# Re-spaced attention pipeline stages (transpose, score, probabilities, values) in the step table of a fused perceiver layer

A Trainium2 kernel in raw Bass, reviewed for correctness before it was run.

## The reference

~~~python
import numpy as np
import jax
import jax.numpy as jnp
def _softmax(x, axis=-1):
    return jax.nn.softmax(x, axis=axis)
def _gelu(x):
    return jax.nn.gelu(x, approximate=True)
def _silu(x):
    return jax.nn.silu(x)
def _sigmoid(x):
    return jax.nn.sigmoid(x)
def _layernorm(x, axis=-1, eps=1e-05):
    m = jnp.mean(x, axis=axis, keepdims=True)
    v = jnp.var(x, axis=axis, keepdims=True)
    return (x - m) / jnp.sqrt(v + eps)
def _scatter_add(tgt, idx, src, axis=0):
    return tgt.at[idx].add(src)
def _segment_sum(src, seg, n):
    return jax.ops.segment_sum(src, seg, n)
kernel_name = 'mk_perceiver_d1_seqx_r8_eab2a7'
def setup_inputs(seed: int=0):
    np.random.seed(seed)
    _w = jnp.asarray
    def _rec_inputs():
        import jax
        import jax.numpy as jnp
        _rk = jax.random.key(seed)
        x = -7.109e-05 + 0.9999 * jax.random.normal(jax.random.fold_in(_rk, 1), (1, 128, 512), jnp.float32)
        _lenS = 128 - jax.random.randint(jax.random.fold_in(_rk, 7), (1,), 0, max(1, 128 // 4) + 1, jnp.int32)
        _lenS2 = 2048 - jax.random.randint(jax.random.fold_in(_rk, 8), (1,), 0, max(1, 2048 // 4) + 1, jnp.int32)
        _ctx_4096P = jax.random.normal(jax.random.fold_in(_rk, 11), (1, 16, 512), jnp.float32)
        _ctx_4096c = jax.random.dirichlet(jax.random.fold_in(_rk, 511), 0.3 * jnp.ones((16,), jnp.float32), (1, 2048))
        _ctx_4096t = jnp.einsum('bsk,bkd->bsd', _ctx_4096c, _ctx_4096P)
        _ctx_4096t = _ctx_4096t * jax.lax.rsqrt(jnp.mean(jnp.square(_ctx_4096t)) + 1e-12) * 0.953939
        ctx_4096 = -0.00010331 + 0.999899 * (_ctx_4096t + 0.3 * jax.random.normal(jax.random.fold_in(_rk, 611), (1, 2048, 512), jnp.float32))
        return (x, ctx_4096)
    x, ctx_4096 = _rec_inputs()
    def _L0_xattn_setup():
        import jax, jax.numpy as jnp
        import numpy as np
        key = jax.random.key(seed)
        k1, k2 = jax.random.split(key)
        B, Lq, Lk, D = (16, 128, 256, 512)
        query = jax.random.normal(k1, (B, Lq, D), dtype=jnp.float32)
        key_t = jax.random.normal(k2, (B, Lk, D), dtype=jnp.float32)
        return {'query': query, 'key': key_t}
    _L0_xattn_all = _L0_xattn_setup()
    _L0_xattn_in = {k: v for k, v in _L0_xattn_all.items() if k in ()}
    del _L0_xattn_all
    def _L0_attn_setup():
        import jax, jax.numpy as jnp
        import numpy as np
        B, S, EMB = (2, 256, 512)
        NHEADS, KVHEADS, HEAD_D = (32, 8, 128)
        SPLITS = (NHEADS * HEAD_D, KVHEADS * HEAD_D, KVHEADS * HEAD_D)
        key = jax.random.key(seed)
        k1, k2, k3 = jax.random.split(key, 3)
        q = jax.random.normal(k1, (B, S, EMB), dtype=jnp.float32)
        w_qkv = jax.random.normal(k2, (sum(SPLITS), EMB), dtype=jnp.float32) * 0.02
        w_dense = jax.random.normal(k3, (EMB, NHEADS * HEAD_D), dtype=jnp.float32) * 0.02
        return {'q': q, 'w_qkv': w_qkv, 'w_dense': w_dense}
    _L0_attn_all = _L0_attn_setup()
    _L0_attn_in = {k: v for k, v in _L0_attn_all.items() if k in ('w_qkv', 'w_dense')}
    del _L0_attn_all
    def _L0_ffn_setup():
        import jax, jax.numpy as jnp
        import numpy as np
        HD, M = (512, 1792)
        key = jax.random.key(seed)
        k_x, k_g, k_u, k_d = jax.random.split(key, 4)
        scale = 1.0 / np.sqrt(HD)
        x = jax.random.normal(k_x, (4, 256, HD), dtype=jnp.float16)
        W_gate = jax.random.normal(k_g, (M, HD), dtype=jnp.float16) * jnp.float16(scale)
        W_up = jax.random.normal(k_u, (M, HD), dtype=jnp.float16) * jnp.float16(scale)
        W_down = jax.random.normal(k_d, (HD, M), dtype=jnp.float16) * jnp.float16(1.0 / np.sqrt(M))
        return {'x': x, 'W_gate': W_gate, 'W_up': W_up, 'W_down': W_down}
    _L0_ffn_all = _L0_ffn_setup()
    _L0_ffn_in = {k: v for k, v in _L0_ffn_all.items() if k in ('W_gate', 'W_up', 'W_down')}
    del _L0_ffn_all
    return {'x': x, 'ctx_4096': ctx_4096, 'L0_attn_w_qkv': _L0_attn_in['w_qkv'], 'L0_attn_w_dense': _L0_attn_in['w_dense'], 'L0_ffn_W_gate': _L0_ffn_in['W_gate'], 'L0_ffn_W_up': _L0_ffn_in['W_up'], 'L0_ffn_W_down': _L0_ffn_in['W_down']}
def reference(x, ctx_4096, L0_attn_w_qkv, L0_attn_w_dense, L0_ffn_W_gate, L0_ffn_W_up, L0_ffn_W_down):
    import jax
    import jax.numpy as jnp
    def _L0_xattn_ref(query, key):
        import jax, jax.numpy as jnp
        import numpy as np
        a = jnp.einsum('bqd,bkd->bqk', query, key)
        e = jax.nn.softmax(a, axis=-1)
        c = jnp.einsum('bqk,bkd->bqd', e, key)
        return c
    def _L0_attn_ref(q, w_qkv, w_dense):
        import jax, jax.numpy as jnp
        import numpy as np
        B, S, EMB = (2, 256, 512)
        NHEADS, KVHEADS, HEAD_D = (32, 8, 128)
        SPLITS = (NHEADS * HEAD_D, KVHEADS * HEAD_D, KVHEADS * HEAD_D)
        Bq, Sq, _ = q.shape
        qkv = q @ w_qkv.T
        qs, ks, vs = jnp.split(qkv, np.cumsum(SPLITS)[:-1], axis=-1)
        G = NHEADS // KVHEADS
        qh = qs.reshape(Bq, Sq, KVHEADS, G, HEAD_D)
        kh = ks.reshape(Bq, Sq, KVHEADS, HEAD_D)
        vh = vs.reshape(Bq, Sq, KVHEADS, HEAD_D)
        scale = 1.0 / jnp.sqrt(jnp.float32(HEAD_D))
        scores = jnp.einsum('bskgd,btkd->bkgst', qh, kh) * scale
        causal = jnp.tril(jnp.ones((Sq, Sq), dtype=bool))
        scores = jnp.where(causal, scores, jnp.finfo(scores.dtype).min)
        probs = jax.nn.softmax(scores, axis=-1)
        attn = jnp.einsum('bkgst,btkd->bskgd', probs, vh)
        attn = attn.reshape(Bq, Sq, NHEADS * HEAD_D)
        return attn @ w_dense.T
    def _L0_ffn_ref(x, W_gate, W_up, W_down):
        import jax, jax.numpy as jnp
        import numpy as np
        HD, M = (512, 1792)
        gate = jnp.einsum('bsh,mh->bsm', x, W_gate)
        up = jnp.einsum('bsh,mh->bsm', x, W_up)
        h = jax.nn.silu(gate) * up
        out = jnp.einsum('bsm,hm->bsh', h, W_down)
        return out
    x = x + _L0_xattn_ref(_layernorm(x, axis=-1), ctx_4096)
    x = x + _L0_attn_ref(_layernorm(x, axis=-1), L0_attn_w_qkv, L0_attn_w_dense)
    x = x + _L0_ffn_ref(_layernorm(x, axis=-1), L0_ffn_W_gate, L0_ffn_W_up, L0_ffn_W_down)
    return x
_drawn_inputs = setup_inputs
def setup_inputs(seed=0):
    import zlib
    import numpy as np
    out = dict(_drawn_inputs(seed))
    spreads = {}
    factors = {}
    for name, (base, spread) in spreads.items():
        noise = np.random.default_rng([zlib.crc32(name.encode()), seed]).standard_normal(out[name].shape)
        drawn = base * np.exp(spread * noise) if base else spread * noise
        out[name] = jnp.asarray(drawn.astype(out[name].dtype))
    for name, factor in factors.items():
        out[name] = (out[name] * factor).astype(out[name].dtype)
    return out
~~~

## The kernel before

This version passed the check below.

~~~python
from contextlib import ExitStack
import concourse.bass as bass
from concourse import mybir
ALU = mybir.AluOpType
ACT = mybir.ActivationFunctionType
AX_X = mybir.AxisListType.X
F32 = mybir.dt.float32
F32R = mybir.dt.float32r
F16 = mybir.dt.float16
BF16 = mybir.dt.bfloat16
U32 = mybir.dt.uint32
P = 128
TB = 4
RAW_SLOTS = 6
EARLY_SLOTS = 3
AHEAD = 4
WT_SLOTS = 14
TP_BANKS = 3
ATT_SLOTS = 4
LEAD = 3
EPS = 1e-5
MASKED = -1e30
def plan_blocks(n_ctx, n_kv, n_q):
    blocks = [("ctx", i) for i in range(n_ctx)]
    others = [(kind, i) for i in range(n_kv) for kind in "kv"]
    assert len(others) == AHEAD
    for g in range(AHEAD):
        blocks += [others[g], ("q", g)]
    for g in range(AHEAD, n_q):
        blocks += [("dense", g - AHEAD), ("q", g)]
    return blocks + [("dense", g) for g in range(n_q - AHEAD, n_q)]
def perceiver_layer_kernel(nc: bass.Bass, x, ctx_in, w_qkv, w_dense, w_gate, w_up, w_down, out):
    _, S, D = x.shape
    SK = ctx_in.shape[1]
    HD = w_dense.shape[1]
    M = w_gate.shape[0]
    DH = 128
    KVD = (w_qkv.shape[0] - HD) // 2
    KVH = KVD // DH
    G = HD // KVD
    BW = TB * P
    assert S == P and D == BW and G == TB and SK % BW == 0 and M % (4 * 64) == 0
    SCALE = float(DH) ** -0.5
    NCTX, NKV, NQ = SK // BW, KVD // BW, HD // BW
    BLOCKS = plan_blocks(NCTX, NKV, NQ)
    NB = len(BLOCKS)
    EARLY_BLOCKS = RAW_SLOTS + EARLY_SLOTS
    NU = NB * TB
    last_unit = {k: b * TB + TB - 1 for b, k in enumerate(BLOCKS)}
    PC_IN = D // 4 // 64
    PC_DN = M // 4 // 64
    JG, JD = M // 32, D // 32
    NF = -(-PC_DN // 2)
    with ExitStack() as ctx:
        def sb(name, shape, dt=F32):
            return ctx.enter_context(nc.sbuf_tensor(name, shape, dt))
        def sem(name):
            return ctx.enter_context(nc.semaphore(name))
        raw = sb("raw", [P, RAW_SLOTS, TB, BW])
        wt_hi = sb("wt_hi", [P, WT_SLOTS, BW], F32R)
        wt_lo = sb("wt_lo", [P, WT_SLOTS, BW], F32R)
        ffn_wt = sb("ffn_wt", [P, 3, M * 2])
        x_sb = sb("x_sb", [P, D])
        x1_sb = sb("x1_sb", [P, D])
        xn_sb = sb("xn_sb", [P, D])
        xT_hi = sb("xT_hi", [P, TB, P], F32R)
        xT_lo = sb("xT_lo", [P, TB, P], F32R)
        kT = sb("kT", [P, KVH, P])
        v_hi = sb("v_hi", [P, KVH, P], F32R)
        v_lo = sb("v_lo", [P, KVH, P], F32R)
        qk_sb = sb("qk_sb", [P, BW])
        qT = sb("qT", [P, G * P])
        p_sb = sb("p_sb", [P, G, P])
        pT_hi = sb("pT_hi", [P, G * P], F32R)
        pT_lo = sb("pT_lo", [P, G * P], F32R)
        aT_hi = sb("aT_hi", [P, ATT_SLOTS, G, P], F32R)
        aT_lo = sb("aT_lo", [P, ATT_SLOTS, G, P], F32R)
        ident = sb("ident", [P, P])
        ident_b = sb("ident_b", [P, P], BF16)
        mask = sb("mask", [P, G, P], BF16)
        stats = sb("stats", [P, 3, 6])
        mv = sb("mv", [P, 3, 2])
        rstd = sb("rstd", [P, 3])
        var_eps = sb("var_eps", [P, 3])
        minus_half = sb("minus_half", [P, 1])
        x_max = sb("x_max", [P, NCTX])
        x_negmax = sb("x_negmax", [P, 2])
        x_sum = sb("x_sum", [P, NCTX])
        x_tot = sb("x_tot", [P, 2])
        s_max = sb("s_max", [P, NQ, G])
        s_negmax = sb("s_negmax", [P, NQ, G])
        s_sum = sb("s_sum", [P, NQ, G])
        s_inv = sb("s_inv", [P, NQ, G])
        flat = ffn_wt[:].rearrange("p a b -> p (a b)")
        xp_sb = flat[:, 0:SK].rearrange("p (b n) -> p b n", b=NCTX)
        xpT_sb = flat[:, SK:2 * SK].rearrange("p (b n) -> p b n", b=NCTX)
        early = flat[:, 2 * SK:2 * SK + EARLY_SLOTS * TB * BW].rearrange("p (s t n) -> p s t n", s=EARLY_SLOTS, t=TB)
        def raw_slot(b):
            if b < EARLY_BLOCKS:
                return b, (raw[:, b] if b < RAW_SLOTS else early[:, b - RAW_SLOTS]), None
            s = (b - EARLY_BLOCKS) % RAW_SLOTS
            return s, raw[:, s], (b - EARLY_BLOCKS if b < EARLY_BLOCKS + RAW_SLOTS else b - RAW_SLOTS)
        def raw_count(b):
            before = raw_slot(b)[2]
            return (0 if b == 0 else 16) if before is None else 16 + raw_count(before)
        GROW = M * 2
        area = raw[:].rearrange("p s t n -> p (s t n)")
        down_at = ((NB - 6 - EARLY_BLOCKS) % RAW_SLOTS) * TB * BW
        down_raw = area[:, down_at:down_at + GROW]
        x2_sb, out_sb = area[:, 0:D], area[:, D:2 * D]
        x3T_hi, x3T_lo = (area[:, n * D:n * D + D // 2].bitcast(F16).rearrange("p (c t) -> p c t", c=TB)
                          for n in (2, 3))
        silu_sb = [area[:, (4 + f) * D:(5 + f) * D] for f in range(NF)]
        h_sb = [area[:, (8 + f) * D:(9 + f) * D] for f in range(NF)]
        assert 12 * D <= down_at and 2 * PC_DN <= WT_SLOTS and 2 * NF <= WT_SLOTS
        down_w = wt_hi
        hT_hi, hT_lo = wt_lo[:, 0:NF], wt_lo[:, NF:2 * NF]
        bank = [ctx.enter_context(nc.psum_tensor(f"bank{i}", [P, BW], F32)) for i in range(8)]
        tp = bank[0:TP_BANKS]
        x_scores = bank[3:3 + NCTX]
        x_out = bank[7]
        scores, xpose, att_out, dense = bank[4:8]
        def proj_bank(n):
            return dense if n % 2 == 0 and n < 2 * NKV + AHEAD else bank[3]
        raw_landed = [sem(f"raw_landed{i}") for i in range(EARLY_BLOCKS)]
        ctx0_landed = [sem(f"ctx0_landed{c}") for c in range(TB)]
        x_landed = sem("x_landed")
        ffn_landed = [sem(f"ffn_landed{i}") for i in range(3)]
        out_stored = sem("out_stored")
        consts_ready = sem("consts_ready")
        unit_transposed = sem("unit_transposed")
        hi_ready = sem("hi_ready")
        lo_ready = sem("lo_ready")
        unit_used = sem("unit_used")
        var_ready = sem("var_ready")
        rstd_ready = sem("rstd_ready")
        norm_ready = sem("norm_ready")
        xpose_ready = sem("xpose_ready")
        normT_hi_ready = sem("normT_hi_ready")
        normT_lo_ready = sem("normT_lo_ready")
        qkT_ready = sem("qkT_ready")
        x_negmax_ready = sem("x_negmax_ready")
        x_exp_ready = sem("x_exp_ready")
        x_pT_ready = sem("x_pT_ready")
        x_pT_copied = sem("x_pT_copied")
        x_pv_done = sem("x_pv_done")
        qk_copied = sem("qk_copied")
        v_hi_ready = sem("v_hi_ready")
        v_lo_ready = sem("v_lo_ready")
        scored = sem("scored")
        negmax_ready = sem("negmax_ready")
        exp_ready = sem("exp_ready")
        inv_ready = sem("inv_ready")
        probs_ready = sem("probs_ready")
        pT_ready = sem("pT_ready")
        pT_hi_ready = sem("pT_hi_ready")
        pT_lo_ready = sem("pT_lo_ready")
        att_ready = sem("att_ready")
        aT_hi_ready = sem("aT_hi_ready")
        aT_lo_ready = sem("aT_lo_ready")
        dve_done = sem("dve_done")
        ffn_wt_ready = [sem(f"ffn_wt_ready{i}") for i in range(3)]
        gate_ready = sem("gate_ready")
        up_ready = sem("up_ready")
        silu_ready = sem("silu_ready")
        h_ready = sem("h_ready")
        hT_ready = sem("hT_ready")
        hT_hi_ready = sem("hT_hi_ready")
        down_w_ready = sem("down_w_ready")
        hT_lo_ready = sem("hT_lo_ready")
        down_done = sem("down_done")
        result_ready = sem("result_ready")
        def block_src(kind, i):
            if kind == "dense":
                return w_dense[:, i * BW:(i + 1) * BW].rearrange("(t p) n -> p t n", p=P)
            rows = {"ctx": ctx_in[0], "q": w_qkv[0:HD], "k": w_qkv[HD:HD + KVD], "v": w_qkv[HD + KVD:]}[kind]
            return rows[i * BW:(i + 1) * BW].rearrange("(t p) n -> p t n", p=P)
        ffn_raw = [ffn_wt[:, 1, :], ffn_wt[:, 2, :], down_raw]
        ffn_dram = [w_gate, w_up, w_down]
        ffn_pc = [PC_IN, PC_IN, PC_DN]
        ffn_j = [JG, JG, JD]
        ffn_step_j = [512 // (32 * pc) for pc in ffn_pc]
        ffn_ops = [j // s for j, s in zip(ffn_j, ffn_step_j)]
        def ffn_view(w, part):
            return ffn_wt[:, w, :].bitcast(F16).rearrange("p (c n h) -> p c n h", c=ffn_pc[w], h=2)[part]
        PROJ = [k for k in BLOCKS if k[0] in "kvq"]
        QK = [k for k in PROJ if k[0] != "v"]
        COPY, XPOSE, SCORE, INVERSE, PROBS, VALUES = range(6)
        when = {}
        for k in PROJ:
            when[k, COPY], when[k, XPOSE] = last_unit[k] + 1, last_unit[k] + 2
            if k[0] == "q":
                before = ("q", k[1] - 1)
                if k[1] > 0:
                    when[k, XPOSE] = max(when[k, XPOSE], when[before, SCORE] + 1)
                    when[k, COPY] = max(when[k, COPY], when[before, XPOSE] + 1)
                when[k, SCORE] = when[k, XPOSE] + 3
                if k[1] > 0:
                    when[k, SCORE] = max(when[k, SCORE], when[before, PROBS])
                when[k, INVERSE] = when[k, SCORE] + 2
                when[k, PROBS] = when[k, SCORE] + 5
                when[k, VALUES] = when[k, PROBS] + 2
        X_AHEAD = NCTX * TB + LEAD + 2
        KV_AHEAD = (NCTX + NKV) * TB
        PV_AHEAD = NCTX * TB + WT_SLOTS
        STEPS = range(NCTX * TB, NU)
        N_LN = 2
        def due(step, stage):
            return [k for k in PROJ if when.get((k, stage)) == step]
        ffn_at = {TB * (NB - 9) + n: (0, n) for n in range(ffn_ops[0])}
        ffn_at |= {TB * (NB - 6) + n: (1, n) for n in range(ffn_ops[1])}
        ffn_at |= {TB * NB - ffn_ops[2] + n: (2, n) for n in range(ffn_ops[2])}
        FFN_AT = EARLY_BLOCKS + RAW_SLOTS
        groups = [min(2, PC_DN - 2 * f) for f in range(NF)]
        gate_bank = [bank[i] for i in (0, 2, 4, 0)]
        up_bank = [bank[i] for i in (1, 3, 6, 1)]
        hT_bank = [bank[i] for i in (5, 2, 5, 2)]
        block = ctx.enter_context(nc.Block())
        @block.sync
        def _(sp):
            sp.dma_start(x_sb[:], x[0]).then_inc(x_landed, 16)
            def load_ffn(w, i):
                pc = ffn_pc[w]
                dst = ffn_raw[w].bitcast(F16).rearrange("p (j d) -> p j d", j=ffn_j[w])
                src = ffn_dram[w][:, i * pc * 64:(i + 1) * pc * 64].rearrange("(j b) d -> b j d", b=32)
                sp.dma_start(dst[32 * i:32 * i + 32], src).then_inc(ffn_landed[w], 16)
            for b, (kind, i) in enumerate(BLOCKS):
                slot, dst, old = raw_slot(b)
                if old is not None and BLOCKS[old][0] == "ctx":
                    sp.wait_ge(x_pv_done, old + 1)
                elif old is not None:
                    sp.wait_ge(unit_transposed, TB * (old + 1))
                if 0 <= b - FFN_AT < 8:
                    load_ffn(*divmod(b - FFN_AT, 4))
                if b == NB - 1:
                    sp.wait_ge(unit_transposed, TB * (NB - 4))
                    for q in range(4):
                        load_ffn(2, q)
                src = block_src(kind, i)
                if b == 0:
                    for c in range(TB):
                        s = slice(c * P, (c + 1) * P)
                        sp.dma_start(dst[:, :, s], src[:, :, s]).then_inc(ctx0_landed[c], 16)
                else:
                    sp.dma_start(dst, src).then_inc(raw_landed[slot], 16)
            sp.wait_ge(result_ready, 1)
            sp.dma_start(out[0], out_sb).then_inc(out_stored, 16)
            sp.wait_ge(out_stored, 16)
        CONSTS = 7
        @block.gpsimd
        def _(pool):
            def inverse_root(k):
                pool.wait_ge(var_ready, k + 1)
                nc.gpsimd.tensor_tensor(rstd[:, k:k + 1], var_eps[:, k:k + 1], minus_half[:],
                                        ALU.pow).then_inc(rstd_ready, 1)
            nc.gpsimd.memset(minus_half[:], -0.5).then_inc(consts_ready, 1)
            nc.gpsimd.memset(ident[:], 0.0).then_inc(consts_ready, 1)
            nc.gpsimd.memset(ident_b[:], 0.0).then_inc(consts_ready, 1)
            nc.gpsimd.memset(mask[:], 0.0).then_inc(consts_ready, 1)
            pool.wait_ge(consts_ready, 4)
            for m in (ident, ident_b):
                nc.gpsimd.affine_select(out=m[:], in_=m[:], compare_op=ALU.not_equal, fill=1.0, base=0,
                                        pattern=[[-1, P]], channel_multiplier=1).then_inc(consts_ready, 1)
            nc.gpsimd.affine_select(out=mask[:], in_=mask[:], compare_op=ALU.is_ge, fill=MASKED, base=0,
                                    pattern=[[0, G], [-1, P]], channel_multiplier=1).then_inc(consts_ready, 1)
            inverse_root(0)
            inverse_root(1)
            for g in range(NQ):
                pool.wait_ge(inv_ready, g + 1)
                nc.gpsimd.tensor_tensor(p_sb[:], p_sb[:], s_inv[:, g, :].unsqueeze(2).to_broadcast([P, G, P]),
                                        ALU.mult).then_inc(probs_ready, 1)
            inverse_root(2)
        @block.tensor
        def _(pe):
            done = [0]
            def transposes_to(n):
                for u in range(done[0], min(n, NU)):
                    b, c = divmod(u, TB)
                    slot, src, _ = raw_slot(b)
                    if b == 0:
                        pe.wait_ge(ctx0_landed[c], 16)
                    elif c == 0:
                        pe.wait_ge(raw_landed[slot], raw_count(b))
                    if u >= TP_BANKS:
                        pe.wait_ge(lo_ready, u - TP_BANKS + 1)
                    for t in range(TB):
                        last = nc.tensor.transpose(tp[u % TP_BANKS][:, t * P:(t + 1) * P],
                                                   src[:, t, c * P:(c + 1) * P], ident[:])
                    last.then_inc(unit_transposed, 1)
                done[0] = max(done[0], min(n, NU))
            def transpose4(dst, tile_of, signal):
                for t in range(TB):
                    last = nc.tensor.transpose(dst[:, t * P:(t + 1) * P], tile_of(t), ident[:])
                last.then_inc(signal, 1)
            def left(n):
                kind, i = PROJ[n]
                if kind == "v":
                    pe.wait_ge(v_lo_ready, i + 1)
                else:
                    pe.wait_ge(qk_copied, QK.index(PROJ[n]) + 1)
            def product(u):
                b, c = divmod(u, TB)
                kind, i = BLOCKS[b]
                first, final = c == 0, c == TB - 1
                if kind == "dense":
                    hi, lo, dst = aT_hi[:, i % ATT_SLOTS, c, :], aT_lo[:, i % ATT_SLOTS, c, :], dense
                    first, final = first and i == 0, final and i == NQ - 1
                    if c == 0:
                        pe.wait_ge(aT_lo_ready, i + 1)
                    if first:
                        left(2 * NKV + AHEAD - 2)
                elif kind == "ctx":
                    hi, lo, dst = xT_hi[:, c, :], xT_lo[:, c, :], x_scores[i]
                    if u == 0:
                        pe.wait_ge(normT_lo_ready, 1)
                else:
                    n = PROJ.index((kind, i))
                    hi, lo, dst = xT_hi[:, c, :], xT_lo[:, c, :], proj_bank(n)
                    if c == 0 and n == 0:
                        pe.wait_ge(normT_lo_ready, 2)
                    elif c == 0 and n >= 2:
                        left(n - 1 if proj_bank(n) is proj_bank(n - 1) else n - 2)
                pe.wait_ge(lo_ready, u + 1)
                w_hi, w_lo = wt_hi[:, u % WT_SLOTS, :], wt_lo[:, u % WT_SLOTS, :]
                nc.tensor.matmul(dst[:], hi, w_hi, start=first, stop=False)
                nc.tensor.matmul(dst[:], hi, w_lo, start=False, stop=False)
                nc.tensor.matmul(dst[:], lo, w_hi, start=False, stop=final).then_inc(unit_used, 1)
            pe.wait_ge(consts_ready, CONSTS)
            transposes_to(1)
            pe.wait_ge(norm_ready, 1)
            transpose4(bank[7], lambda t: xn_sb[:, t * P:(t + 1) * P], xpose_ready)
            for u in range(NCTX * TB):
                transposes_to(u + LEAD + 1)
                product(u)
            transposes_to(X_AHEAD)
            for b in range(NCTX):
                pe.wait_ge(x_exp_ready, b + 1)
                transpose4(x_scores[b], lambda t: xp_sb[:, b, t * P:(t + 1) * P], x_pT_ready)
            for b in range(NCTX):
                pe.wait_ge(x_pT_copied, b + 1)
                for t in range(TB):
                    mm = nc.tensor.matmul(x_out[:], xpT_sb[:, b, t * P:(t + 1) * P], raw[:, b, t, :],
                                          start=(b == 0 and t == 0), stop=(b == NCTX - 1 and t == TB - 1))
                mm.then_inc(x_pv_done, 1)
                if b == 0:
                    transposes_to(KV_AHEAD)
                if b == NCTX - 2:
                    transposes_to(KV_AHEAD + TP_BANKS)
            transposes_to(PV_AHEAD)
            pe.wait_ge(norm_ready, 2)
            transpose4(xpose, lambda t: xn_sb[:, t * P:(t + 1) * P], xpose_ready)
            transposed = {"qk": 0, "probs": 0}
            def xpose_left():
                if transposed["qk"] > 0:
                    pe.wait_ge(qkT_ready, transposed["qk"])
                if transposed["probs"] > 0:
                    pe.wait_ge(pT_lo_ready, transposed["probs"])
            def transpose_qk(j):
                pe.wait_ge(qk_copied, j + 1)
                xpose_left()
                transposed["qk"] += 1
                transpose4(xpose, lambda t: qk_sb[:, t * P:(t + 1) * P], xpose_ready)
            def score(g):
                pe.wait_ge(qkT_ready, QK.index(("q", g)) + 1)
                if g >= 1:
                    pe.wait_ge(exp_ready, G * g)
                nc.tensor.matmul(scores[:], ident_b[:], mask[:].rearrange("p g t -> p (g t)"),
                                 start=True, stop=False)
                for h in range(G):
                    s = slice(h * P, (h + 1) * P)
                    mm = nc.tensor.matmul(scores[:, s], qT[:, s], kT[:, g, :], start=False, stop=(h == G - 1))
                mm.then_inc(scored, 1)
            def transpose_probs(g):
                pe.wait_ge(probs_ready, g + 1)
                xpose_left()
                transposed["probs"] += 1
                transpose4(xpose, lambda t: p_sb[:, t, :], pT_ready)
            def values(g):
                pe.wait_ge(pT_lo_ready, g + 1)
                if g % TB == 0:
                    pe.wait_ge(v_lo_ready, g // TB + 1)
                if g >= 1:
                    pe.wait_ge(aT_lo_ready, g)
                nc.tensor.matmul(att_out[:], v_hi[:, g, :], pT_hi[:], start=True, stop=False)
                nc.tensor.matmul(att_out[:], v_hi[:, g, :], pT_lo[:], start=False, stop=False)
                nc.tensor.matmul(att_out[:], v_lo[:, g, :], pT_hi[:], start=False, stop=True).then_inc(att_ready, 1)
            for step in STEPS:
                transposes_to(step + LEAD + 1)
                for kind, i in due(step, XPOSE):
                    if kind != "v":
                        transpose_qk(QK.index((kind, i)))
                for kind, i in due(step, SCORE):
                    if kind == "q":
                        score(i)
                for kind, i in due(step, PROBS):
                    if kind == "q":
                        transpose_probs(i)
                for kind, i in due(step, VALUES):
                    if kind == "q":
                        values(i)
                product(step)
            pe.wait_ge(norm_ready, 3)
            xpose_left()
            transpose4(xpose, lambda t: xn_sb[:, t * P:(t + 1) * P], xpose_ready)
            def gate_up(f):
                n = 64 * groups[f]
                if f == 0:
                    pe.wait_ge(normT_lo_ready, 3)
                    for w in range(2):
                        pe.wait_ge(ffn_wt_ready[w], ffn_ops[w])
                if f == NF - 1:
                    pe.wait_ge(h_ready, 1)
                for w, dst, signal in ((0, gate_bank[f], gate_ready), (1, up_bank[f], up_ready)):
                    view = ffn_wt[:, w, :].bitcast(F16).rearrange("p (c i m h) -> p c i m h", c=PC_IN, i=4, h=2)
                    for c in range(TB):
                        mv_w = view[:, c // 2, :, 128 * f:128 * f + n, c % 2]
                        o = dst[:, 0:4 * n].rearrange("p (i m) -> p i m", i=4)
                        nc.tensor.matmul(o, x3T_hi[:, c, :], mv_w, start=(c == 0), stop=False)
                        mm = nc.tensor.matmul(o, x3T_lo[:, c, :], mv_w, start=False, stop=(c == TB - 1))
                    mm.then_inc(signal, 1)
            def transpose_h(f):
                pe.wait_ge(h_ready, f + 1)
                if f >= 2:
                    pe.wait_ge(hT_lo_ready, f - 1)
                for t in range(2 * groups[f]):
                    last = nc.tensor.transpose(hT_bank[f][:, t * P:(t + 1) * P], h_sb[f][:, t * P:(t + 1) * P], ident[:])
                last.then_inc(hT_ready, 1)
            def down(f):
                pe.wait_ge(hT_lo_ready, f + 1)
                for t in range(2 * groups[f]):
                    k = 4 * f + t
                    pe.wait_ge(down_w_ready, k + 1)
                    nc.tensor.matmul(x_out[:], hT_hi[:, f, t * P:(t + 1) * P], down_w[:, k, :], start=(k == 0), stop=False)
                    mm = nc.tensor.matmul(x_out[:], hT_lo[:, f, t * P:(t + 1) * P], down_w[:, k, :], start=False,
                                          stop=(k == 2 * PC_DN - 1))
                if f == NF - 1:
                    mm.then_inc(down_done, 1)
            for f in range(NF + 2):
                if f < NF:
                    gate_up(f)
                if 1 <= f <= NF:
                    transpose_h(f - 1)
                if f >= 2:
                    down(f - 2)
        @block.scalar
        def _(act):
            done = [0]
            def highs_to(n):
                for u in range(done[0], min(n, NU)):
                    act.wait_ge(unit_transposed, u + 1)
                    if u >= WT_SLOTS:
                        act.wait_ge(unit_used, u - WT_SLOTS + 1)
                    nc.scalar.activation(wt_hi[:, u % WT_SLOTS, :], tp[u % TP_BANKS][:], ACT.Copy).then_inc(hi_ready, 1)
                done[0] = max(done[0], min(n, NU))
            highs_to(1)
            act.wait_ge(xpose_ready, 1)
            nc.scalar.activation(xT_hi[:].rearrange("p c t -> p (c t)"), bank[7][:], ACT.Copy).then_inc(normT_hi_ready, 1)
            for u in range(NCTX * TB):
                highs_to(u + LEAD + 1)
            highs_to(X_AHEAD)
            act.wait_ge(x_negmax_ready, 1)
            for b in range(NCTX):
                nc.scalar.activation(xp_sb[:, b, :], x_scores[b][:], ACT.Exp, bias=x_negmax[:, 0:1],
                                     accum_out=x_sum[:, b:b + 1]).then_inc(x_exp_ready, 1)
            highs_to(PV_AHEAD)
            act.wait_ge(xpose_ready, 2)
            nc.scalar.activation(xT_hi[:].rearrange("p c t -> p (c t)"), xpose[:], ACT.Copy).then_inc(normT_hi_ready, 1)
            for step in STEPS:
                highs_to(step + LEAD + 1)
                for kind, i in due(step, COPY):
                    act.wait_ge(unit_used, last_unit[kind, i] + 1)
                    src = proj_bank(PROJ.index((kind, i)))
                    if kind == "v":
                        nc.scalar.activation(v_hi[:, TB * i:TB * i + TB, :].rearrange("p h e -> p (h e)"), src[:],
                                             ACT.Copy).then_inc(v_hi_ready, 1)
                    else:
                        j = QK.index((kind, i))
                        act.wait_ge(xpose_ready, N_LN + j)
                        nc.scalar.activation(qk_sb[:], src[:], ACT.Copy).then_inc(qk_copied, 1)
                for kind, i in due(step, XPOSE):
                    if kind == "v":
                        continue
                    act.wait_ge(xpose_ready, N_LN + QK.index((kind, i)) + 1)
                    if kind == "k":
                        dst = kT[:, TB * i:TB * i + TB, :].rearrange("p h t -> p (h t)")
                    else:
                        dst = qT[:]
                        if i >= 1:
                            act.wait_ge(scored, i)
                    nc.scalar.activation(dst, xpose[:], ACT.Copy).then_inc(qkT_ready, 1)
                for kind, i in due(step, SCORE):
                    if kind != "q":
                        continue
                    act.wait_ge(negmax_ready, i + 1)
                    if i >= 1:
                        act.wait_ge(pT_ready, i)
                    for h in range(G):
                        nc.scalar.activation(p_sb[:, h, :], scores[:, h * P:(h + 1) * P], ACT.Exp,
                                             bias=s_negmax[:, i, h:h + 1], scale=SCALE,
                                             accum_out=s_sum[:, i, h:h + 1]).then_inc(exp_ready, 1)
                for kind, i in due(step, PROBS):
                    if kind != "q":
                        continue
                    act.wait_ge(pT_ready, i + 1)
                    if i >= 1:
                        act.wait_ge(att_ready, i)
                    nc.scalar.activation(pT_hi[:], xpose[:], ACT.Copy).then_inc(pT_hi_ready, 1)
                for kind, i in due(step, VALUES):
                    if kind != "q":
                        continue
                    act.wait_ge(att_ready, i + 1)
                    if i >= ATT_SLOTS:
                        act.wait_ge(unit_used, last_unit["dense", i - ATT_SLOTS] + 1)
                    nc.scalar.activation(aT_hi[:, i % ATT_SLOTS].rearrange("p h t -> p (h t)"), att_out[:],
                                         ACT.Copy).then_inc(aT_hi_ready, 1)
            act.wait_ge(xpose_ready, N_LN + len(QK) + 1)
            act.wait_ge(unit_transposed, NU)
            nc.scalar.activation(x3T_hi.rearrange("p c t -> p (c t)"), xpose[:], ACT.Copy).then_inc(normT_hi_ready, 1)
            act.wait_ge(ffn_wt_ready[2], ffn_ops[2])
            view = ffn_wt[:, 2, :].bitcast(F16).rearrange("p (c n h) -> p c h n", c=PC_DN, h=2)
            def down_weights(k0, k1):
                for k in range(k0, min(k1, 2 * PC_DN)):
                    nc.scalar.activation(down_w[:, k, :], view[:, k // 2, k % 2, :], ACT.Copy).then_inc(down_w_ready, 1)
            down_weights(0, 7)
            for f in range(NF + 1):
                if f < NF:
                    n = 256 * groups[f]
                    act.wait_ge(gate_ready, f + 1)
                    nc.scalar.activation(silu_sb[f][:, 0:n], gate_bank[f][:, 0:n], ACT.Silu).then_inc(silu_ready, 1)
                if f >= 1:
                    n = 256 * groups[f - 1]
                    act.wait_ge(hT_ready, f)
                    nc.scalar.activation(hT_hi[:, f - 1, 0:n], hT_bank[f - 1][:, 0:n], ACT.Copy).then_inc(hT_hi_ready, 1)
                down_weights(7 + 3 * f, 10 + 3 * f)
        @block.vector
        def _(dve):
            chain = [0]
            def link(ins):
                chain[0] += 1
                ins.then_inc(dve_done, 1)
                dve.wait_ge(dve_done, chain[0])
            done = [0]
            def lows_to(n):
                for u in range(done[0], min(n, NU)):
                    dve.wait_ge(hi_ready, u + 1)
                    nc.vector.tensor_tensor(wt_lo[:, u % WT_SLOTS, :], tp[u % TP_BANKS][:],
                                            wt_hi[:, u % WT_SLOTS, :].bitcast(F32), ALU.subtract).then_inc(lo_ready, 1)
                done[0] = max(done[0], min(n, NU))
            def paired(v, c):
                return v.rearrange("p (i c a h) -> p c h i a", i=4, c=c, h=2)
            def chunked(v, c):
                return v.rearrange("p (c h i a) -> p c h i a", c=c, h=2, i=4)
            def norm(k, src):
                link(nc.vector.bn_stats(stats[:, k, :], src))
                link(nc.vector.bn_aggr(mv[:, k, :], stats[:, k, :]))
                nc.vector.tensor_scalar(var_eps[:, k:k + 1], mv[:, k, 1:2], EPS, None, ALU.add).then_inc(var_ready, 1)
                dve.wait_ge(rstd_ready, k + 1)
                parts = [(xn_sb[:], src)]
                if k == 2:
                    parts = [(chunked(xn_sb[:], PC_IN)[:, c], paired(src, PC_IN)[:, c]) for c in range(PC_IN)]
                for dst, part in parts:
                    last = nc.vector.tensor_scalar(dst, part, mv[:, k, 0:1], rstd[:, k:k + 1], ALU.subtract, ALU.mult)
                last.then_inc(norm_ready, 1)
            def ffn_transpose(w, n):
                if n == 0:
                    dve.wait_ge(ffn_landed[w], 64)
                    if w >= 1:
                        dve.wait_ge(ffn_wt_ready[w - 1], ffn_ops[w - 1])
                j0, j1 = n * ffn_step_j[w], (n + 1) * ffn_step_j[w]
                pc = ffn_pc[w]
                src = ffn_raw[w].bitcast(U32)[:, j0 * pc * 32:j1 * pc * 32]
                dst = ffn_wt[:, w, :].bitcast(U32).rearrange("p (c j b) -> p j c b", c=pc, b=32)[:, j0:j1]
                nc.vector.transpose(dst, src.rearrange("p (j c a) -> p j c a", c=pc, a=32)).then_inc(ffn_wt_ready[w], 1)
            dve.wait_ge(x_landed, 16)
            norm(0, x_sb[:])
            lows_to(1)
            dve.wait_ge(normT_hi_ready, 1)
            nc.vector.tensor_tensor(xT_lo[:].rearrange("p c t -> p (c t)"), bank[7][:],
                                    xT_hi[:].rearrange("p c t -> p (c t)").bitcast(F32),
                                    ALU.subtract).then_inc(normT_lo_ready, 1)
            for u in range(NCTX * TB):
                lows_to(u + LEAD + 1)
                if u % TB == TB - 1:
                    b = u // TB
                    dve.wait_ge(unit_used, u + 1)
                    nc.vector.tensor_reduce(x_max[:, b:b + 1], x_scores[b][:], AX_X, ALU.max).then_inc(dve_done, 1)
                    chain[0] += 1
            dve.wait_ge(dve_done, chain[0])
            link(nc.vector.tensor_reduce(x_negmax[:, 1:2], x_max[:], AX_X, ALU.max))
            nc.vector.tensor_scalar(x_negmax[:, 0:1], x_negmax[:, 1:2], -1.0, None, ALU.mult).then_inc(x_negmax_ready, 1)
            lows_to(X_AHEAD)
            for b in range(NCTX):
                dve.wait_ge(x_pT_ready, b + 1)
                nc.vector.tensor_copy(xpT_sb[:, b, :], x_scores[b][:]).then_inc(x_pT_copied, 1)
            link(nc.vector.tensor_reduce(x_tot[:, 0:1], x_sum[:], AX_X, ALU.add))
            link(nc.vector.reciprocal(x_tot[:, 1:2], x_tot[:, 0:1]))
            lows_to(KV_AHEAD + TP_BANKS)
            dve.wait_ge(x_pv_done, NCTX)
            link(nc.vector.scalar_tensor_tensor(out=x1_sb[:], in0=x_out[:], scalar=x_tot[:, 1:2], in1=x_sb[:],
                                                op0=ALU.mult, op1=ALU.add))
            norm(1, x1_sb[:])
            dve.wait_ge(normT_hi_ready, 2)
            nc.vector.tensor_tensor(xT_lo[:].rearrange("p c t -> p (c t)"), xpose[:],
                                    xT_hi[:].rearrange("p c t -> p (c t)").bitcast(F32),
                                    ALU.subtract).then_inc(normT_lo_ready, 1)
            for step in STEPS:
                lows_to(step + LEAD + 1)
                for kind, i in due(step, COPY):
                    if kind == "v":
                        dve.wait_ge(v_hi_ready, i + 1)
                        s = slice(TB * i, TB * i + TB)
                        nc.vector.tensor_tensor(v_lo[:, s, :].rearrange("p h e -> p (h e)"),
                                                proj_bank(PROJ.index((kind, i)))[:],
                                                v_hi[:, s, :].rearrange("p h e -> p (h e)").bitcast(F32),
                                                ALU.subtract).then_inc(v_lo_ready, 1)
                for kind, i in due(step, SCORE):
                    if kind != "q":
                        continue
                    dve.wait_ge(scored, i + 1)
                    link(nc.vector.tensor_reduce(s_max[:, i, :], scores[:].rearrange("p (g t) -> p g t", g=G),
                                                 AX_X, ALU.max))
                    nc.vector.tensor_scalar(s_negmax[:, i, :], s_max[:, i, :], -SCALE, None,
                                            ALU.mult).then_inc(negmax_ready, 1)
                if step in ffn_at:
                    ffn_transpose(*ffn_at[step])
                for kind, i in due(step, INVERSE):
                    if kind != "q":
                        continue
                    dve.wait_ge(exp_ready, G * (i + 1))
                    nc.vector.reciprocal(s_inv[:, i, :], s_sum[:, i, :]).then_inc(inv_ready, 1)
                for kind, i in due(step, PROBS):
                    if kind != "q":
                        continue
                    dve.wait_ge(pT_hi_ready, i + 1)
                    nc.vector.tensor_tensor(pT_lo[:], xpose[:], pT_hi[:].bitcast(F32), ALU.subtract)\
                        .then_inc(pT_lo_ready, 1)
                for kind, i in due(step, VALUES):
                    if kind != "q":
                        continue
                    dve.wait_ge(aT_hi_ready, i + 1)
                    nc.vector.tensor_tensor(aT_lo[:, i % ATT_SLOTS].rearrange("p h t -> p (h t)"), att_out[:],
                                            aT_hi[:, i % ATT_SLOTS].rearrange("p h t -> p (h t)").bitcast(F32),
                                            ALU.subtract).then_inc(aT_lo_ready, 1)
            dve.wait_ge(unit_used, NU)
            link(nc.vector.tensor_tensor(x2_sb, dense[:], x1_sb[:], ALU.add))
            norm(2, x2_sb)
            dve.wait_ge(normT_hi_ready, 3)
            nc.vector.tensor_tensor(x3T_lo.rearrange("p c t -> p (c t)"), xpose[:],
                                    x3T_hi.rearrange("p c t -> p (c t)"), ALU.subtract).then_inc(normT_lo_ready, 1)
            for f in range(NF + 1):
                if f < NF:
                    n = 256 * groups[f]
                    dve.wait_ge(silu_ready, f + 1)
                    dve.wait_ge(up_ready, f + 1)
                    c = groups[f]
                    for k in range(c):
                        last = nc.vector.tensor_tensor(chunked(h_sb[f][:, 0:n], c)[:, k],
                                                       paired(up_bank[f][:, 0:n], c)[:, k],
                                                       paired(silu_sb[f][:, 0:n], c)[:, k], ALU.mult)
                    last.then_inc(h_ready, 1)
                if f >= 1:
                    n = 256 * groups[f - 1]
                    dve.wait_ge(hT_hi_ready, f)
                    nc.vector.tensor_tensor(hT_lo[:, f - 1, 0:n], hT_bank[f - 1][:, 0:n],
                                            hT_hi[:, f - 1, 0:n].bitcast(F32), ALU.subtract).then_inc(hT_lo_ready, 1)
            dve.wait_ge(down_done, 1)
            nc.vector.tensor_tensor(out_sb, x_out[:], x2_sb, ALU.add).then_inc(result_ready, 1)
_INS = ["x", "ctx_4096", "L0_attn_w_qkv", "L0_attn_w_dense", "L0_ffn_W_gate", "L0_ffn_W_up", "L0_ffn_W_down"]
def kernel(**inputs):
    import numpy as np
    import concourse.bacc as bacc
    from concourse.bass_utils import run_bass_kernel_spmd
    nc = bacc.Bacc("TRN2", target_bir_lowering=False, num_devices=1)
    arrays, args = {}, []
    for name in _INS:
        a = np.ascontiguousarray(inputs[name])
        arrays[f"in_{name}"] = a
        args.append(nc.dram_tensor(f"in_{name}", a.shape, mybir.dt.from_np(a.dtype), kind="ExternalInput").ap())
    out = nc.dram_tensor("out", inputs["x"].shape, F32, kind="ExternalOutput").ap()
    perceiver_layer_kernel(nc, *args, out)
    r = run_bass_kernel_spmd(nc, [arrays], core_ids=[0])
    return r.results[0]["out"]
~~~

## The change

The kernel streams weight blocks through transposes and split hi/lo matmuls, one unit per step, and threads the stages of each attention group between the units according to the table `when`. The change re-spaces those stages so that the tensor engine reaches each one after its producers on the other engines have had time to finish. The q/k transpose moves one step later after the projection copy, and the score keeps its step. The probability transpose and the values product each get one more step of slack for the exp, inverse, scaling and pT split chain.

~~~diff
--- before.py
+++ after.py
@@ -187,20 +187,20 @@
         QK = [k for k in PROJ if k[0] != "v"]
         COPY, XPOSE, SCORE, INVERSE, PROBS, VALUES = range(6)
         when = {}
         for k in PROJ:
-            when[k, COPY], when[k, XPOSE] = last_unit[k] + 1, last_unit[k] + 2
+            when[k, COPY], when[k, XPOSE] = last_unit[k] + 1, last_unit[k] + 3
             if k[0] == "q":
                 before = ("q", k[1] - 1)
                 if k[1] > 0:
                     when[k, XPOSE] = max(when[k, XPOSE], when[before, SCORE] + 1)
                     when[k, COPY] = max(when[k, COPY], when[before, XPOSE] + 1)
-                when[k, SCORE] = when[k, XPOSE] + 3
+                when[k, SCORE] = when[k, XPOSE] + 2
                 if k[1] > 0:
                     when[k, SCORE] = max(when[k, SCORE], when[before, PROBS])
                 when[k, INVERSE] = when[k, SCORE] + 2
-                when[k, PROBS] = when[k, SCORE] + 5
-                when[k, VALUES] = when[k, PROBS] + 2
+                when[k, PROBS] = when[k, SCORE] + 6
+                when[k, VALUES] = when[k, PROBS] + 3
         X_AHEAD = NCTX * TB + LEAD + 2
         KV_AHEAD = (NCTX + NKV) * TB
         PV_AHEAD = NCTX * TB + WT_SLOTS
         STEPS = range(NCTX * TB, NU)
~~~

## The check

The check is the build for the chip, then a run in the instruction-level simulator with its race detector on. The run must end, and the outputs must be finite and agree with the reference within bounds. The ways it can end:

A. it passes
B. a data race: two accesses to the same memory (SBUF, PSUM or DRAM) that nothing orders, a PSUM bank conflict among them
C. a semaphore race: a wait that different increments can meet, or an increment or clear that is not ordered with a wait and can change what the wait sees
D. deadlock or hang: instructions wait on each other for ever, whether the build finds the cycle, the simulator stops, or the run times out
E. NaN or inf turns up in an output or on the way
F. wrong values: finite, but they differ from the reference by more than the check allows
G. a read of memory that was never written or still holds another tile's data, or an access out of bounds
H. the build refuses the kernel: no space, an operand or instruction that the hardware rules do not allow, or a check of the builder such as low-precision accumulation
I. the chip stops the program with an error

## The review, before the run

The diff changes only the table `when`. Every wait and increment stays, so the risk is in the program order of each engine against those waits.

**Table with real numbers.** NCTX=4, NKV=2, NQ=8. BLOCKS is ctx0-3 at 0-3, then k0,q0,v0,q1,k1,q2,v1,q3 at 4-11. Next come dense0,q4,dense1,q5,dense2,q6,dense3,q7 at 12-19, and dense4-7 at 20-23. NB=24, NU=96, and STEPS is 16..95.

- Before: for a q block, XPOSE, SCORE, PROBS and VALUES fall at last+2, +5, +10 and +12.
- After: they fall at last+3, +5, +11 and +14. The `max` clauses never bind (for q7, SCORE is 84 and q6's PROBS is 82).

**xpose bank (bank 5).** PE writes it; ACT and DVE read it. `xpose_left()` waits on `qkT_ready` and `pT_lo_ready`. The order of uses is unchanged: k0 at 22, q0 at 26, q1 then probs0 at 34, k1 at 38, q2 then probs1 at 42. Safe.

**qk_sb.** The ACT copy waits `xpose_ready, N_LN + j`. The copy at 20 comes first; those at 24, 32, 36, 40, 48 each follow the previous transpose at 22, 26, 34, 38, 42. Safe.

**qT, p_sb, scores.** qT is rewritten after `act.wait_ge(scored, i)`, and p_sb after `pT_ready, i` (probs0 at 34, score1 at 36). `score` waits `exp_ready, G * g`, which covers the DVE max as well. Safe.

**pT, att_out.** pT_hi is rewritten after `att_ready, i` (values0 at 37, probs1 at 42), and att_out after `aT_lo_ready, g`. Safe.

**aT slots.** Reuse waits on `unit_used` of dense i-4. For i=7 that is unit 75, well before step 93. Safe.

**Projection banks, FFN staging, raw slots.** COPY steps and `ffn_at` are unchanged. All stages still land inside STEPS, the last being q7's VALUES at 93, so no stage is dropped.

**Dense consumption against VALUES.** This deserves the least trust. `product` for a dense block executes `pe.wait_ge(aT_lo_ready, i + 1)` at c == 0. The increment comes from DVE after ACT's aT_hi copy, which waits `att_ready, i + 1`. That is signalled by `values(i)` on PE itself. So VALUES of q i must come no later than the step of dense i's first unit; in the same step it runs before `product(step)`.

| i | VALUES before | VALUES after | dense i first unit |
|---|---|---|---|
| 0 | 35 | 37 | 48 |
| 3 | 59 | 61 | 72 |
| 4 | 67 | 69 | 80 |
| 5 | 75 | 77 | 84 |
| 6 | 83 | 85 | 88 |
| 7 | 91 | 93 | 92 |

The last row is inverted. q7 is block 19 with last unit 79, giving XPOSE 82, SCORE 84, PROBS 90, VALUES 93. dense7 is block 23 and starts at unit 92.

At step 92 PE issues the wait for `aT_lo_ready` >= 8. Only seven values products have been issued, so `att_ready` and `aT_lo_ready` can reach only 7. `values(7)` sits behind that wait in PE's own stream.

ACT at step 93 waits for `att_ready` 8, and DVE waits for `aT_hi_ready` 8. Pool waits for `var_ready` 3 and SP for `result_ready`. No engine can move. The Trainium skill's "Debugging Trainium Hangs" page names this kind: an unsatisfiable set of semaphore waits.

The earlier table had one step of slack here, 91 against 92. The change adds two steps, and no assert relates VALUES to the dense blocks.

**Earlier failures.** Shapes, dtypes, allocations and instructions are unchanged, so the build has nothing new to refuse. Up to step 92 every buffer reuse is still guarded by the same semaphore, so no new race or stale read appears. Numerics are never reached.

Chances: A 2%, B 1%, C 1%, D 94%, E 0%, F 1%, G 1%, H 0%, I 0%.

Forecast: D.

## The result

The version deadlocked.

~~~text
DeadlockException: Deadlock detected!
simulate(): machine quiescent with 16 timeline(s) still parked — deadlock:
  core 0 I-109: parked on SemWait { wait: SyncWait { sync_type: semaphore, id: 162, ant_name: Some("result_ready"), wait_mode: sem_ge_imm, wait_value: Some(1), wait_reg: None }, receive_overhead_ns: 0 }
  core 0 I-1307: parked on SemWait { wait: SyncWait { sync_type: semaphore, id: 148, ant_name: Some("aT_lo_ready"), wait_mode: sem_ge_imm, wait_value: Some(8), wait_reg: None }, receive_overhead_ns: 12 }
  core 0 I-148: parked on SemWait { wait: SyncWait { sync_type: semaphore, id: 123, ant_name: Some("var_ready"), wait_mode: sem_ge_imm, wait_value: Some(3), wait_reg: None }, receive_overhead_ns: 35 }
  core 0 I-1903: parked on SemWait { wait: SyncWait { sync_type: semaphore, id: 146, ant_name: Some("att_ready"), wait_mode: sem_ge_imm, wait_value: Some(8), wait_reg: None }, receive_overhead_ns: 4 }
  core 0 I-2287: parked on SemWait { wait: SyncWait { sync_type: semaphore, id: 147, ant_name: Some("aT_hi_ready"), wait_mode: sem_ge_imm, wait_value: Some(8), wait_reg: None }, receive_overhead_ns: 7 }
  core 0 I-2288: parked on DeviceAcquire { device: Engine { engine: DVE, component: WAIT_STAGE }, role: OTHER, parts: DeviceParts { mask: 65535, mode: 0 } }
  core 0 I-2289: parked on DeviceAcquire { device: Engine { engine: DVE, component: WAIT_STAGE }, role: OTHER, parts: DeviceParts { mask: 65535, mode: 0 } }
  core 0 I-2291: parked on DeviceAcquire { device: Engine { engine: DVE, component: WAIT_STAGE }, role: OTHER, parts: DeviceParts { mask: 65535, mode: 0 } }
  core 0 I-2293: parked on DeviceAcquire { device: Engine { engine: DVE, component: WAIT_STAGE }, role: OTHER, parts: DeviceParts { mask: 65535, mode: 0 } }
  core 0 I-2295: parked on DeviceAcquire { device: Engine { engine: DVE, component: WAIT_STAGE }, role: OTHER, parts: DeviceParts { mask: 65535, mode: 0 } }
  core 0 I-2297: parked on DeviceAcquire { device: Engine { engine: DVE, component: WAIT_STAGE }, role: OTHER, parts: DeviceParts { mask: 65535, mode: 0 } }
  core 0 I-2299: parked on DeviceAcquire { device: Engine { engine: DVE, component: WAIT_STAGE }, role: OTHER, parts: DeviceParts { mask: 65535, mode: 0 } }
  core 0 I-2300: parked on DeviceAcquire { device: Engine { engine: DVE, component: WAIT_STAGE }, role: OTHER, parts: DeviceParts { mask: 65535, mode: 0 } }
  core 0 I-2329: parked on DeviceAcquire { device: Engine { engine: Pool, component: WAIT_STAGE }, role: OTHER, parts: DeviceParts { mask: 65535, mode: 0 } }
  Core 0: PE waits for DVE, DVE waits for ACT, ACT waits for PE.
[cut]
~~~

## Why

**The lines.** The fault is the sum of two offsets:

- `when[k, PROBS] = when[k, SCORE] + 6`
- `when[k, VALUES] = when[k, PROBS] + 3`

Together they move VALUES of every q group from `last_unit` + 12 to `last_unit` + 14. For q7 that is one step too far.

**The arithmetic.** q7 is block 19, so its last unit is 79. XPOSE falls at 82, SCORE at 84, PROBS at 90 and VALUES at 93. None of the `max` clauses binds. dense7 is block 23, so its first unit is 92.

**The order on PE.** In the step loop, `values(i)` is issued in the step given by VALUES, just before that step's `product(step)`. Step 92 holds no values call, so PE goes on to `product(92)`. With c == 0 and i = 7 it issues `pe.wait_ge(aT_lo_ready, i + 1)`, which asks for 8. `values(7)` stands in step 93, later in PE's own stream.

The missing increment is produced as follows:

1. `values(7)` on PE signals `att_ready`.
2. ACT at q7's VALUES waits `act.wait_ge(att_ready, i + 1)`, copies `aT_hi`, and signals `aT_hi_ready`.
3. DVE waits `dve.wait_ge(aT_hi_ready, i + 1)`, subtracts, and signals `aT_lo_ready`.

Step 1 is behind the wait that step 3 must release.

**The tool's message.** Each counter can reach only 7, and the parked waits on `aT_lo_ready`, `att_ready` and `aT_hi_ready` all ask for 8. The value identifies the place. The other PE wait on `aT_lo_ready`, in `values`, asks for g and so at most 7, which leaves only dense7's product. The other ACT wait on `att_ready`, at PROBS, likewise asks for at most 7. The summary gives the same ring: "PE waits for DVE, DVE waits for ACT, ACT waits for PE."

The waits for `var_ready` 3 (Pool, `inverse_root(2)`) and `result_ready` 1 (SP, before the final store) are consequences. The `DeviceAcquire` lines on WAIT_STAGE read as later instructions queued behind a parked one.

**Lines with no part in it.** The XPOSE change to + 3 and the SCORE change to + 2 cancel: SCORE stays at `last_unit` + 5, so they do not move VALUES.

**Repair.** None is shown. VALUES may be as late as step 92, because within a step `values` precedes `product`. Taking back one step is therefore enough by the arithmetic: PROBS at SCORE + 5, or VALUES at PROBS + 2. Either puts q7's VALUES at 92 (not run). Restoring both lines puts it at 91, the step used by the version that passed (not run together with the new XPOSE offset).

By the code, any of these removes this inversion, since `values(7)` then precedes the wait in PE's stream. An assert that VALUES of q i is no later than `TB * BLOCKS.index(("dense", i))` would not repair the table, but would refuse one with this fault while the kernel is built (not run).

**Not settled.** The run does not show that the one-step repair passes, or whether the wider spacing would save time.

## On a chip

The same hang would be expected on a chip, because the wait that cannot be met and the matmul that starts the chain to meet it are in one instruction stream. The Trainium skill's "TensorE: Matmul & The Clock Gate" page says matmuls stay in program order and only weight loads are pulled ahead, so the hardware would not bring `values(7)` forward. This rests on that page and the code; no chip run is shown.

## The review in hindsight

The forecast was right, and so was the cause. The deciding step was to set VALUES against the first unit of the matching dense block for individual groups, instead of judging the offsets in general. Rows 0 and 3 to 6 of the table are comfortable or at least positive; only "7 | 91 | 93 | 92" is inverted.

The review also placed the waiter and the holder in PE's code order: "`values(7)` sits behind that wait in PE's own stream." It predicted waits for 8 on `att_ready` and `aT_hi_ready`, `var_ready` 3 on Pool and `result_ready` on SP, and the tool printed all of these.

No real flaw shows. Its list of `qk_sb` copies stops at 48 and leaves out q4 to q7, but those groups follow the same offsets and the conclusion holds.

## What to carry to other kernels

When a static step table is re-spaced, recompute the last group as well as a typical one: the tail of the schedule often has the least slack, and here it had a single step. For each wait on an engine, trace the chain of instructions that leads to its increment; any of them on the same engine must come earlier in that engine's code. Where a table encodes such an order, assert it next to the table, because correct semaphores cannot mend a wait placed, in one engine's stream, ahead of an instruction that its increment depends on.
